# A change to a kernel

A Trainium2 kernel in raw Bass. Each change is traced through the code before it is run; then its result is given, and at the end why.

## The inputs

From the reference program:

~~~python
kernel_name = 'mk_cond_resid_d4_seqx_r8_c07b4d'
~~~

The reference program's inputs, by name, type and shape:

~~~text
x: float32 [32, 32, 256]
itok_B_1_198: int32 [32]
itok_B_0_6: int32 [32]
itok_Bx257_0_4111: int32 [32, 257]
itok_B_37_3939: int32 [32]
itok_B_0_15: int32 [32]
L0_cond_weights: float32 [200, 32, 32]
L1_cond_W: float32 [256, 256]
L1_cond_A: float32 [8, 16, 256]
L1_cond_Bm: float32 [8, 256, 16]
L1_cond_scalings: float32 [8]
L2_cond_Wq: float32 [256, 256]
L2_cond_Wk: float32 [128, 256]
L2_cond_Wv: float32 [128, 256]
L2_cond_Wo: float32 [256, 256]
L2_cond_q_norm_scale: float32 [32]
L2_cond_k_norm_scale: float32 [32]
L2_cond_k_blocks: float32 [4112, 4, 16, 32]
L2_cond_v_blocks: float32 [4112, 4, 16, 32]
L3_cond_W: float32 [16, 256, 256]
L3_cond_b: float32 [16, 256]
~~~

## The kernel

This version passes the check below. Parts that the changes do not touch are left out, as marked.

~~~python
from contextlib import ExitStack
import numpy as np
import concourse.bass as bass
from concourse import mybir
from concourse.alu_op_type import AluOpType as ALU
ACT = mybir.ActivationFunctionType
AX = mybir.AxisListType
F32 = mybir.dt.float32
BF16 = mybir.dt.bfloat16
I32 = mybir.dt.int32
P = 128
B, T, D = 32, 32, 256
KC = D // P
B4 = P // T
NT = B // B4
H, G, HD = 8, 4, 32
GS = H // G
KV = G * HD
BLOCK, WINDOW, NBLK = 16, 128, 257
SLOTS = 257
NPOOL = 16 * NBLK
SCALE = float(D) ** -0.5
EPS = 1e-6
THETA = 10000.0
ADAPTERS, RANK = 8, 16
EXPERTS = 16
NCOND = 200
KEYS = 160
KB = KEYS - P
WB = 11
WROWS = WB * BLOCK
SEQ_U = 11
UNITS = [(0, 11), (11, 11), (22, 10)]
NW = 3
NWI = B * NW
NEW0 = 0
WIN0 = NEW0 + B * T
NROWS = WIN0 + B * WROWS
BIG = 1e30
TURN, PV = 6, 7
KEEP_O, PROJECT, KEEP_X3, LAYER3, RESULT = (PV + i for i in (1, 1, 2, 2, 3))
TAIL = RESULT + 1
AHEAD = 10
TWO_PI_HI = 6.28125
TWO_PI_MID = 0.0019350051879882812
TWO_PI_LO = 2 * np.pi - TWO_PI_HI - TWO_PI_MID
ROUND = 12582912.0
PI_SAFE = 3.1415925
EARLY = ("unit_seq", "unit_blk", "unit_row", "wr_seq", "wr_blk", "wr_row", "in_tile", "quad", "inv")
LATE = ("ident",)
# ... lines 51 to 75 left out
        self.at, self.data, n = {}, [], 0
# ... lines 77 to 86 left out
def program(nc, x, cond, adapter_idx, table, kv_lens, expert_ids, W0, W1, A1, B1, s1, Wq, Wk, Wv, Wo, q_norm, k_norm,
# ... lines 88 to 90 left out
    def sb(name, shape, dt=F32):
        return ctx.enter_context(nc.sbuf_tensor(name, shape, dt))
    def sem(name):
        return ctx.enter_context(nc.semaphore(name))
    with ctx:
        mix_rows = nc.dram_tensor("mix_rows", [B * T, T], F32).ap()
        kv_rows = nc.dram_tensor("kv_rows", [NROWS, 2 * KV], F32).ap()
        cst = sb("cst", [P, cols.width])
        def C(name, parts=P, a=0, b=None):
            lo, hi = cols.at[name]
            return cst[0:parts, lo + a:(hi if b is None else lo + b)]
# ... lines 102 to 110 left out
        AT = sb("AT", [P, KC, P])
        BT = sb("BT", [P, D])
        xin = sb("xin", [P, NT, D])
# ... lines 114 to 129 left out
        warm = sb("warm", [P, 2])
        blk = sb("blk", [P, 3, BLOCK * KV])
        qsq, qcs, qsn = (blk[:, i, :].rearrange("p (n c) -> p n c", n=NT) for i in range(3))
        blkp = sb("blkp", [P, 2, BLOCK * KV])
        lens_i = sb("lens_i", [P, B + 1], I32)
        cond_i = sb("cond_i", [B, 1], I32)
# ... lines 136 to 148 left out
        diag = sb("diag", [P, 4, P])
        hit = sb("hit", [P, B * WB])
        later = sb("later", [P, NWI])
        wr = sb("wr", [P, 4, BLOCK])
        bits_i = sb("bits_i", [P, 4], I32)
        bits = sb("bits", [P, 4])
        rows = sb("rows", [B, 3, WROWS])
        rowA = sb("rowA", [P, B], I32)
        rowB = sb("rowB", [P, NT], I32)
        scal = sb("scal", [P, 1])
        amask = sb("amask", [P, B])
        pos = sb("pos", [P, NT])
        ang = sb("ang", [P, NT, 2, HD // 2])
        turns = sb("turns", [P, NT, 2, HD // 2])
        trig = sb("trig", [P, NT, 2, HD // 2])
        ns = sb("ns", [P, 2, 2, HD])
        rot = sb("rot", [P, 2, 2, NT, HD])
        hi = sb("hi", [P, B])
        sel8 = sb("sel8", [P, NT, B4])
        mask = sb("mask", [P, B, KEYS], BF16)
        kvA_own = sb("kvA", [P, B // 2, 2 * KV])
        over_blkp = blkp[:, :, :].rearrange("p i c -> p (i c)").rearrange("p (b c) -> p b c", c=2 * KV)
        kvA = lambda b, c: kvA_own[:, b, c] if b < B // 2 else over_blkp[:, b - B // 2, c]
        kvB_own = sb("kvB", [P, NT // 2, 2 * KV])
        VBD = xin[:, 0:4, :].rearrange("p n c -> p (n c)").rearrange("p (g b c) -> p g b c", g=2, b=B4)
        kvB = lambda g, c: kvB_own[:, g, c] if g < NT // 2 else xin[:, g, c]
        KT = sb("KT", [P, 2, B4, KEYS])
        QT = sb("QT", [P, NT, B4, GS * T])
        S = sb("S", [P, 2, 2, KEYS])
        pr = sb("pr", [P, 2, 2, B4, KEYS])
        prB = sb("prB", [P, 2, 2, B4, KB])
        nb = sb("nb", [P, 4, 2])
        rs = sb("rs", [P, 8, 2])
        ri = sb("ri", [P, 8, 2])
        PTA = sb("PTA", [P, 3, 2, P])
        PTB = sb("PTB", [P, 2, 2, P])
        oT = sb("oT", [P, 2, B4, GS, T])
        x3T = sb("x3T", [P, 2, KC, P])
        NE = 8
        We_own = sb("We", [P, NE // 2, KC, D])
        over_kvn = kvn[:, :, :].rearrange("p n c -> p (n c)").rearrange("p (e c o) -> p e c o", e=NE // 2, c=KC)
        We = lambda b: (We_own if b % NE < NE // 2 else over_kvn)[:, b % (NE // 2), :, :]
        be = sb("be", [P, 2, D])
        res = nat[:, :, 0, :]
        over_kvA = kvA_own[:, :, :].rearrange("p b c -> p (b c)").rearrange("p (i c) -> p i c", i=2)
        blk_src = [blk[:, 0, :], blk[:, 1, :], blk[:, 2, :], over_kvA[:, 0, :], over_kvA[:, 1, :],
                   kvn[:, :, :].rearrange("p n c -> p (n c)")]
        blk_dst = [blkp[:, 0, :], blkp[:, 1, :], QT[:, :, :, :].rearrange("p n b c -> p (n b c)"),
                   We_own[:, :, :, :].rearrange("p e c o -> p (e c o)"), blk[:, 2, :], over_kvA[:, 0, :]]
        bank = [ctx.enter_context(nc.psum_tensor(f"bank{i}", [P, 512], F32)) for i in range(8)]
        s_cst0 = sem("cst_early_loaded")
        s_cst, s_lens, s_cond, s_adp, s_ids, s_x = (sem(f"{n}_loaded") for n in ("cst", "lens", "cond", "adp", "ids", "x"))
        s_scal, s_norms, s_wo_l, s_wop = (sem(n) for n in ("scal_loaded", "norms_loaded", "wo_loaded", "wo_permuted"))
# ... lines 202 to 205 left out
        s_mixg, s_mixs, s_mixw = sem("mix_gathered"), sem("mix_in_scratch"), sem("mix_loaded")
        s_kn, s_ksin, s_qn, s_qsin, s_pb = (sem(n) for n in ("k_scaled", "k_sines_ready", "q_scaled", "q_sines_ready", "tail_probs_ready"))
        s_bl = [sem(f"blocks_loaded{i}") for i in range(6)]
        s_perm = [sem(f"blocks_permuted{i}") for i in range(6)]
        s_winw = [sem(f"window_written{i}") for i in range(6)]
        s_neww = sem("new_rows_written")
        s_diag, s_brd, s_inr, s_cnt, s_val, s_nrow, s_rowf, s_rowT, s_rowi = (
            sem(n) for n in ("diagonals_ready", "blocks_broadcast", "writers_ready", "overwrites_counted", "valid_ready",
                             "new_row_found", "key_rows_ready", "key_rows_turned", "key_rows_int"))
        s_wt, s_wtA, s_wtD = sem("weights_turned"), sem("weights_kept_act"), sem("weights_kept_dve")
        s_mix = sem("mix_ready")
        s_l0, s_x1A, s_x1D = sem("mix_done"), sem("x1_kept_act"), sem("x1_kept_dve")
        s_xa, s_xas, s_l1, s_x2 = sem("down_done"), sem("down_kept"), sem("layer1_done"), sem("x2_kept")
        s_am = sem("adapter_mask_ready")
        s_kvp, s_kvk, s_qp, s_qk = sem("kv_projected"), sem("kv_kept"), sem("q_projected"), sem("q_kept")
        s_an, s_tr, s_rt = sem("angles_ready"), sem("trig_ready"), sem("rotation_ready")
        s_ss, s_rt2, s_nstep, s_kready, s_qready = (
            sem(n) for n in ("sums_ready", "roots_ready", "norm_step", "k_ready", "q_ready"))
        s_hi, s_dist, s_mask = sem("middles_ready"), sem("distances_ready"), sem("masks_ready")
        dist = lambda g: pr[:, g % 2, g // 2 % 2, :, :]
        s_kvA = [sem(f"kvA_loaded{i}") for i in range(B)]
        s_kvB = [sem(f"kvB_loaded{i}") for i in range(NT)]
        s_kt, s_kta, s_ktb = sem("k_turned"), sem("kA_kept"), sem("kB_kept")
        s_qtr, s_qt = sem("q_turned"), sem("qT_kept")
        s_vbd = sem("v_diagonal_ready")
        s_sc, s_mx, s_exp, s_ri, s_pn = (sem(n) for n in (
            "scores_ready", "max_ready", "exp_ready", "inverse_ready", "probs_ready"))
        s_pt, s_pts, s_pv, s_ot = sem("probs_turned"), sem("probs_kept"), sem("pv_done"), sem("o_kept")
        s_wo, s_x3, s_l3, s_res = sem("wo_done"), sem("x3_kept"), sem("layer3_done"), sem("result_ready")
        s_we = [sem(f"expert_loaded{i}") for i in range(NE)]
        s_be = [sem(f"expert_bias_loaded{i}") for i in range(2)]
        s_out = [sem(f"output_written{i}") for i in range(2)]
        k_heads = lambda h: kvn[:, 4 * h:4 * h + 4, 0:KV].rearrange("p n (h e) -> p n h e", e=HD)
        q_heads = lambda h: qn[:, 4 * h:4 * h + 4, :].rearrange("p n (h e) -> p n h e", e=HD)
        of_half = lambda t, h: t[:, 4 * h:4 * h + 4, :].rearrange("p n (h e) -> p n h e", e=HD)
        k_sq, k_sin = (lambda h: of_half(ksq, h)), (lambda h: of_half(ksn, h))
        q_sq, q_cos, q_sin = (lambda h: of_half(qsq, h)), (lambda h: of_half(qcs, h)), (lambda h: of_half(qsn, h))
        table_of = lambda j, k, h, nh: rot[:, j, k, 4 * h:4 * h + 4, :].unsqueeze(2).broadcast_to([P, 4, nh, HD])
        turned = lambda m: m // B4 * (B4 + 1) + m % B4 + 2
        block = ctx.enter_context(nc.Block())
        pool_k = k_blocks.rearrange("n g o d -> n (g o d)")
        pool_v = v_blocks.rearrange("n g o d -> n (g o d)")
        LOADS = [(u, kv) for u in range(3) for kv in range(2)]
        def permutation(i):
            n = UNITS[LOADS[i][0]][1] * WB
            return (blk_src[i][0:n, :].rearrange("p (g o d) -> p g o d", g=G, o=BLOCK),
                    blk_dst[i][0:n, :].rearrange("p (o g d) -> p g o d", o=BLOCK, g=G))
        out_rows = out.rearrange("b t d -> (b t) d").rearrange("(n p) d -> n p d", p=P)
        @block.sync
        def _(sp):
            sp.dma_start(cond_i[:, :], cond.unsqueeze(1)).then_inc(s_cond, 16)
            sp.dma_start(lens_i[:, 0:B], kv_lens.partition_broadcast(P)).then_inc(s_lens, 16)
            sp.dma_start(cst[:, 0:cols.early], consts[:, 0:cols.early]).then_inc(s_cst0, 16)
            sp.dma_start(nat[:, :, 0, :], W1.rearrange("(c p) d -> p c d", p=P)).then_inc(s_w1, 16)
            for j in range(2):
                sp.dma_start(xin[:, 4 * j:4 * j + 4, :],
                             x.rearrange("b c t -> (b c) t").rearrange("(n p) t -> p n t", p=P)[:, 4 * j:4 * j + 4, :]) \
                    .then_inc(s_x, 16)
            sp.wait_ge(s_mixg, 16)
            sp.dma_start(mix_rows.rearrange("(b c) d -> b (c d)", c=T), mixg).then_inc(s_mixs, 16)
            sp.wait_ge(s_mixs, 16)
            sp.dma_start(mixw[:, :, :], mix_rows.rearrange("(n p) d -> p n d", p=P)).then_inc(s_mixw, 16)
            sp.dma_start(nat[:, 0, 2, :], Wk).then_inc(s_kvw, 16)
            sp.dma_start(nat[:, 1, 2, :], Wv).then_inc(s_kvw, 16)
            sp.dma_start(nat[:, :, 1, :], Wq.rearrange("(c p) d -> p c d", p=P)).then_inc(s_qw, 16)
            for i in (2, 0, 3, 4, 1, 5):
                u, kv = LOADS[i]
                b0, nb_ = UNITS[u]
                n = nb_ * WB
                sp.wait_ge(s_perm[i], 1)
                r0 = WIN0 + b0 * WROWS
                dst = kv_rows[r0:r0 + n * BLOCK, kv * KV:(kv + 1) * KV].rearrange("(p o) c -> p o c", o=BLOCK)
                sp.dma_start(dst, blk_dst[i][0:n, :].rearrange("p (o c) -> p o c", o=BLOCK)).then_inc(s_winw[i], 16)
            for h in range(2):
                sp.wait_ge(s_kready, h + 1)
                r0 = NEW0 + 4 * h * P
                sp.dma_start(kv_rows[r0:r0 + 4 * P, :].rearrange("(j p) c -> p j c", p=P),
                             kvn[:, 4 * h:4 * h + 4, :]).then_inc(s_neww, 16)
            sp.wait_ge(s_ids, 16)
            sp.wait_ge(s_winw[3], 16)
            def expert(b):
                g = b // B4
                if b >= NE:
                    sp.wait_ge(s_l3, (b - NE) // B4 + 1)
                if g >= 2 and b % B4 == 0:
                    sp.wait_ge(s_res, g - 1)
                if b == NE // 2:
                    sp.wait_ge(s_neww, 32)
                e = sp.value_load(ids_i[0:1, b:b + 1], min_val=0, max_val=EXPERTS - 1)
                sp.dma_start(We(b), W3[bass.ds(e, 1), :, :].rearrange("e (c p) o -> p (e c) o", p=P)) \
                    .then_inc(s_we[b % NE], 16)
                sp.dma_start(be[T * (b % B4):T * (b % B4) + T, g % 2, :],
                             b3[bass.ds(e, 1), :].rearrange("e o -> (e o)").partition_broadcast(T)).then_inc(s_be[g % 2], 16)
            for b in range(NE):
                expert(b)
            nxt = NE
            for g in range(NT):
                while nxt < B and (nxt - NE) // B4 <= g and not (nxt % B4 == 0 and nxt // B4 - 1 > g):
                    expert(nxt)
                    nxt += 1
                sp.wait_ge(s_res, g + 1)
                sp.dma_start(out_rows[g], res[:, g % 2, :]).then_inc(s_out[g % 2], 16)
            assert nxt == B
            for j in range(2):
                sp.wait_ge(s_out[j], 16 * NT // 2)
        @block.gpsimd
        def _(pool):
            pool.memset(ones[:, :], 1.0).then_inc(s_set, 1)
            pool.memset(lens_i[:, B:B + 1], 0).then_inc(s_set, 1)
            pool.memset(eps[:, :], EPS).then_inc(s_set, 1)
            pool.wait_ge(s_cond, 16)
            pool.indirect_dma_start(out=mixg, out_offset=None, in_=W0.rearrange("s c d -> s (c d)"),
                                    in_offset=bass.IndirectOffsetOnAxis(ap=cond_i[:, :], axis=0)).then_inc(s_mixg, 16)
            pool.wait_ge(s_tidx, 1)
            table_1 = table.rearrange("b s -> (b s)").unsqueeze(1)
            for u in range(4):
                n = UNITS[u][1] * WB if u < 3 else NWI
                pool.indirect_dma_start(out=tab_i[0:n, u:u + 1], out_offset=None, in_=table_1,
                                        in_offset=bass.IndirectOffsetOnAxis(ap=tidx_i[0:n, u:u + 1], axis=0)).then_inc(s_tab, 16)
            pool.wait_ge(s_wo_l, 16)
            for oc in range(KC):
                pool.tensor_copy(wo_s[:, oc, :].rearrange("p (s g d) -> p g s d", s=GS, g=G),
                                 nat[:, oc, 3, :].rearrange("p (g s d) -> p g s d", g=G, s=GS)).then_inc(s_wop, 1)
            pool.wait_ge(s_tab, 64)
            def load_blocks(i):
                u, kv = LOADS[i]
                n = UNITS[u][1] * WB
                pool.indirect_dma_start(out=blk_src[i][0:n, :], out_offset=None, in_=(pool_k, pool_v)[kv],
                                        in_offset=bass.IndirectOffsetOnAxis(ap=tab_i[0:n, u:u + 1], axis=0)).then_inc(s_bl[i], 16)
            for i in range(5):
                load_blocks(i)
            pool.wait_ge(s_mixs, 16)
            load_blocks(5)
            for i in (0, 1):
                src, dst = permutation(i)
                pool.wait_ge(s_bl[i], 16)
                pool.tensor_copy(dst, src).then_inc(s_perm[i], 1)
            for h in range(2):
                pool.wait_ge(s_kn, h + 1)
                pool.tensor_tensor(k_sin(h), k_heads(h), table_of(1, 1, h, G), ALU.mult).then_inc(s_ksin, 1)
            def gather_b(g):
                pool.indirect_dma_start(out=kvB(g, slice(0, 2 * KV)), out_offset=None, in_=kv_rows,
                                        in_offset=bass.IndirectOffsetOnAxis(ap=rowB[:, g:g + 1], axis=0)) \
                    .then_inc(s_kvB[g], 16)
            def gather_a(b):
                if b % B4 == 0:
                    gather_b(b // B4)
                pool.indirect_dma_start(out=kvA(b, slice(0, 2 * KV)), out_offset=None, in_=kv_rows,
                                        in_offset=bass.IndirectOffsetOnAxis(ap=rowA[:, b:b + 1], axis=0)).then_inc(s_kvA[b], 16)
            pool.wait_ge(s_l0, 4)
            pool.wait_ge(s_rowi, 5)
            for i in range(6):
                pool.wait_ge(s_winw[i], 16)
            pool.wait_ge(s_neww, 32)
            for b in range(AHEAD):
                gather_a(b)
            pool.wait_ge(s_cst0, 16)
            for n in range(B + 2):
                if n % B4 == 3 and n // B4 < NT:
                    g = n // B4
                    pool.wait_ge(s_kvB[g], 16)
                    if g >= 2:
                        pool.wait_ge(s_pv, B4 * (g - 1))
                    pool.tensor_tensor(VBD[:, g % 2, :, :],
                                       kvB(g, slice(KV, 2 * KV)).unsqueeze(1).broadcast_to([P, B4, KV]),
                                       C("quad").unsqueeze(2).broadcast_to([P, B4, KV]), ALU.mult).then_inc(s_vbd, 1)
                if n >= 2:
                    k = n - 2
                    pool.wait_ge(s_ri, k + 1)
                    pool.tensor_tensor(prB[:, k // B4 % 2, :, k % B4, :], pr[:, k // B4 % 2, :, k % B4, P:KEYS],
                                       ri[:, k % 8, :].unsqueeze(2).broadcast_to([P, 2, KB]), ALU.mult).then_inc(s_pb, 1)
                if n + AHEAD < B:
                    gather_a(n + AHEAD)
        @block.scalar
        def _(act):
            act.dma_start(cst[:, cols.early:], consts[:, cols.early:]).then_inc(s_cst, 16)
            act.dma_start(natA[:, :], A1.rearrange("n r d -> (n r) d")).then_inc(s_ab, 16)
            for oc in range(KC):
                act.dma_start(natB[:, oc, :].rearrange("p (n r) -> p n r", r=RANK),
                              B1[:, oc * P:(oc + 1) * P, :].rearrange("n o r -> o n r")).then_inc(s_ab, 16)
            act.dma_start(adp_i[:, :], adapter_idx.partition_broadcast(P)).then_inc(s_adp, 16)
            act.dma_start(scal[:, :], s1.unsqueeze(1).broadcast_to([ADAPTERS, RANK])).then_inc(s_scal, 16)
            for j, w in enumerate((q_norm, k_norm)):
                act.dma_start(ns[:, j, 0, :], w.partition_broadcast(P)).then_inc(s_norms, 16)
            act.dma_start(ids_i[:, :], expert_ids.unsqueeze(0)).then_inc(s_ids, 16)
            act.dma_start(nat[:, :, 3, :], Wo.rearrange("(c p) d -> p c d", p=P)).then_inc(s_wo_l, 16)
            def keep_weights(nth, src, dst):
                act.wait_ge(s_wt, nth)
                act.copy(dst[:, :, :], bank[src][:, :].rearrange("p (c o) -> p c o", c=2)).then_inc(s_wtA, 1)
            keep_weights(1, 0, W1T)
            for h in range(2):
                act.wait_ge(s_l0, 2 * h + 1)
                act.copy(x1T[:, 0, 512 * h:512 * h + 512], bank[(5, 0)[h]][:, :]).then_inc(s_x1A, 1)
            keep_weights(3, 4, WoT)
            for i in (2, 3):
                src, dst = permutation(i)
                act.wait_ge(s_bl[i], 16)
                act.copy(dst, src).then_inc(s_perm[i], 1)
            keep_weights(4, 2, WkvT)
            def distances(g):
                if g == 0:
                    act.wait_ge(s_hi, 1)
                if g >= 4:
                    act.wait_ge(s_mask, g - 3)
                for j in range(B4):
                    act.activation(dist(g)[:, j, :], C("iota"), ACT.Square, bias=hi[:, B4 * g + j:B4 * g + j + 1]) \
                        .then_inc(s_dist, 1)
# ... lines 413 to 415 left out
            act.activation(warm[:, 0:1], eps[:, 0:1], ACT.Sqrt)
            act.wait_ge(s_cst0, 16)
            act.wait_ge(s_cst, 16)
            distances(0)
            distances(1)
            act.wait_ge(s_perm[5], 1)
            for t in range(NT // 2):
                act.wait_ge(s_kvp, t + 1)
                b_ = bank[1 + t][:, :].rearrange("p (j c) -> p j c", j=2)
                act.copy(kvn[:, 2 * t:2 * t + 2, :], b_).then_inc(s_kvk, 1)
                act.activation(ksq[:, 2 * t:2 * t + 2, :], b_[:, :, 0:KV], ACT.Square).then_inc(s_kvk, 1)
                if t % 2:
                    h = t // 2
                    act.wait_ge(s_ss, h + 1)
                    act.activation(rstdk[:, 4 * h:4 * h + 4, :], ssk[:, 4 * h:4 * h + 4, :], ACT.Sqrt,
                                   bias=eps[:, 0:1], scale=1.0 / HD).then_inc(s_rt2, 1)
                    distances(2 + h)
            act.wait_ge(s_perm[0], 1)
            act.wait_ge(s_perm[1], 1)
            act.wait_ge(s_winw[4], 16)
            for t in range(NT // 2):
# ... lines 437 to 440 left out
                if t % 2:
# ... lines 442 to 446 left out
                    act.activation(rstd[:, 4 * h:4 * h + 4, :], ssq[:, 4 * h:4 * h + 4, :], ACT.Sqrt,
                                   bias=eps[:, 0:1], scale=1.0 / HD).then_inc(s_rt2, 1)
                    if h == 0:
                        distances(4)
                        distances(5)
            act.activation(warm[:, 1:2], eps[:, 0:1], ACT.Exp)
            def keep_q(h):
                for i in range(2):
                    act.wait_ge(s_qtr, 2 * h + i + 1)
                    if h == 0 and i == 0:
                        act.wait_ge(s_winw[2], 16)
                    for j in range(2):
                        act.copy(QT[:, 4 * h + 2 * i + j, :, :].rearrange("p b (s t) -> p s b t", s=GS),
                                 bank[((5, 6), (0, 7))[h][i]][:, j * D:j * D + D].rearrange("p (s b t) -> p s b t", s=GS, b=B4)) \
                            .then_inc(s_qt, 1)
            def keep_kb(g):
                act.wait_ge(s_kt, 2 * g + 2)
                if g >= 2:
                    act.wait_ge(s_sc, 2 * B4 * (g - 1))
                act.copy(KT[:, g % 2, :, P:KEYS], bank[1][:, 0:P].rearrange("p (b r) -> p b r", b=B4)).then_inc(s_ktb, 1)
            def keep_probs(seq):
                g, j = divmod(seq, B4 + 1)
                act.wait_ge(s_pt, seq + 1)
                if j == 0:
                    if g >= 2:
                        act.wait_ge(s_pv, B4 * (g - 1))
                    dst = PTB[:, g % 2, :, :]
                else:
                    m = B4 * g + j - 1
                    if m >= 3:
                        act.wait_ge(s_pv, m - 2)
                    dst = PTA[:, m % 3, :, :]
                act.copy(dst, bank[5 + seq % 2][:, 0:2 * P].rearrange("p (u r) -> p u r", u=2)).then_inc(s_pts, 1)
# ... lines 480 to 482 left out
            for n in range(B + TURN):
                if n < B:
                    act.wait_ge(s_mx, 2 * n + 2)
                    if n >= 2 * B4:
                        m = n - 2 * B4
                        act.wait_ge(s_pt, turned(m))
                        act.wait_ge(s_pb, m + 1)
                    for u in range(2):
                        act.activation(pr[:, n // B4 % 2, u, n % B4, :], S[:, n % 2, u, :], ACT.Exp,
# ... lines 492 to 501 left out
        def _(dve):
            ix = [0]
            def step(ins):
                ix[0] += 1
                ins.then_inc(s_ix, 1)
                dve.wait_ge(s_ix, ix[0])
# ... lines 508 to 517 left out
            step(cp(slot[:, :, :], slot_i[:, :, :]))
            dve.wait_ge(s_cst0, 16)
            step(tt(sel[:, 0:3, 0:SEQ_U], slot[:, 0, :].rearrange("p (u b) -> p u b", b=SEQ_U),
                    C("unit_seq").unsqueeze(1).broadcast_to([P, 3, SEQ_U]), ALU.mult))
# ... lines 522 to 529 left out
            step(tt(hi[:, :], lens[:, 0:B], first[:, 0:B], ALU.subtract))
            ts(hi[:, :], hi[:, :], -1.0, (WINDOW - 1) / 2, ALU.mult, ALU.add).then_inc(s_ix, 1)
            ix[0] += 1
            dve.wait_ge(s_ix, ix[0])
# ... lines 534 to 538 left out
            for k in range(2):
                tt(ang[:, :, k, :], pos[:, :].unsqueeze(2).broadcast_to([P, NT, HD // 2]),
                   C("inv").unsqueeze(1).broadcast_to([P, NT, HD // 2]), ALU.mult).then_inc(s_ix, 1)
            ix[0] += 2
            dve.wait_ge(s_ix, ix[0])
# ... lines 544 to 553 left out
            def masks(g):
                dve.wait_ge(s_dist, B4 * (g + 1))
                ts(mask[:, B4 * g:B4 * g + B4, :], dist(g), (WINDOW / 2) ** 2, -BIG, ALU.is_ge, ALU.mult).then_inc(s_mask, 1)
            dve.wait_ge(s_wt, 2)
            cp(AT[:, :, :], bank[1][:, 0:D].rearrange("p (c o) -> p c o", c=KC)).then_inc(s_wtD, 1)
            cp(BT[:, :], bank[1][:, D:2 * D]).then_inc(s_wtD, 1)
            for h in range(2):
# ... lines 561 to 563 left out
                for t in range(4 * h, 4 * h + 4):
                    tt(mix[:, t, :].rearrange("p (q d) -> p q d", q=B4),
                       mixw[:, t, :].unsqueeze(1).broadcast_to([P, B4, T]),
                       C("quad").unsqueeze(2).broadcast_to([P, B4, T]), ALU.mult).then_inc(s_ix, 1)
                ix[0] += 4
                dve.wait_ge(s_ix, ix[0])
                tt(mix[:, n4, :], mix[:, n4, :], ident.unsqueeze(1).broadcast_to([P, 4, P]), ALU.add).then_inc(s_mix, 1)
            dve.wait_ge(s_adp, 16)
            dve.wait_ge(s_scal, 16)
            step(cp(amask[:, :], adp_i[:, :]))
            ts(amask[:, :], amask[:, :], C("adapter"), scal[:, 0:1], ALU.is_equal, ALU.mult).then_inc(s_am, 1)
            def scale_down(h):
                dve.wait_ge(s_xa, h + 1)
                tt(xaT[:, 512 * h:512 * h + 512].rearrange("p (b t) -> p b t", t=T),
                   bank[2 + h][:, :].rearrange("p (b t) -> p b t", t=T),
                   amask[:, 16 * h:16 * h + 16].unsqueeze(2).broadcast_to([P, 16, T]), ALU.mult).then_inc(s_xas, 1)
            def residual(k):
                oc, h = k % 2, k // 2
                dve.wait_ge(s_l1, k + 1)
                if k == 0:
                    dve.wait_ge(s_x1A, 2)
                    dve.wait_ge(s_x1D, 2)
                tt(x2T[:, oc, 512 * h:512 * h + 512], bank[(4, 5, 6, 0)[k]][:, :],
                   x1T[:, oc, 512 * h:512 * h + 512], ALU.add).then_inc(s_x2, 1)
            def permute(i, source_of):
                src, dst = permutation(i)
                dve.wait_ge(s_bl[i], 16)
                dve.wait_ge(s_perm[source_of], 1)
                cp(dst, src).then_inc(s_perm[i], 1)
# ... lines 593 to 598 left out
            for u in range(4):
                n = UNITS[u][1] * WB if u < 3 else NWI
                ts(diag[0:n, u, 0:n], C("ident", n, 0, n), tab[0:n, u:u + 1], None, ALU.mult).then_inc(s_diag, 1)
            for h in range(2):
                dve.wait_ge(s_l0, 2 * h + 2)
# ... lines 604 to 611 left out
            stt(later[0:NWI, :], bank[7][0:NWI, B * WB:B * WB + NWI], tab[0:NWI, 3:4], C("later", NWI),
                ALU.is_equal, ALU.mult).then_inc(s_inr, 1)
            ts(hit[0:NWI, :], bank[7][0:NWI, 0:B * WB], tab[0:NWI, 3:4], None, ALU.is_equal).then_inc(s_inr, 1)
            dve.wait_ge(s_am, 1)
            scale_down(0)
            dve.wait_ge(s_cnt, 1)
            step(stt(wr[0:NWI, 1, :], bank[7][0:NWI, 448:448 + BLOCK], 0.0, wr[0:NWI, 2, :], ALU.is_equal, ALU.mult))
            tt(wr[0:NWI, 3, :], wr[0:NWI, 1, :], wr[0:NWI, 0, :], ALU.mult).then_inc(s_val, 1)
            scale_down(1)
            step(tt(sel[0:B, 1, 0:B], slot[0:B, 1, 0:B], C("ident", B, 0, B), ALU.mult))
# ... lines 622 to 629 left out
            for k in (1, 2, 3):
                ts(bits[0:B, k:k + 1], bits[0:B, k:k + 1], 1.0 / (1 << k), None, ALU.mult).then_inc(s_ix, 1)
            ix[0] += 3
            dve.wait_ge(s_ix, ix[0])
# ... lines 634 to 637 left out
            for kc in range(KC):
                cp(WqT[:, kc, :, :].rearrange("p s (g d) -> p s g d", g=G),
                   bank[3][:, kc * D:(kc + 1) * D].rearrange("p (g s d) -> p s g d", g=G, s=GS)).then_inc(s_wtD, 1)
            dve.wait_ge(s_nrow, 1)
            step(stt(rows[:, 0, :], bank[7][0:B, 0:WROWS], 0.0, C("win_row", B), ALU.is_equal, ALU.mult))
# ... lines 643 to 658 left out
            for j in range(2):
                for k in range(2):
                    for hf in range(2):
                        e = slice(HD // 2 * hf, HD // 2 * hf + HD // 2)
                        tt(rot[:, j, k, :, e], trig[:, :, 1 - k, :],
                           ns[:, j, k, e].unsqueeze(1).broadcast_to([P, NT, HD // 2]), ALU.mult).then_inc(s_rt, 1)
            dve.wait_ge(s_rt, 8)
            nstep = [0]
            def nlink(ins):
                nstep[0] += 1
                ins.then_inc(s_nstep, 1)
                dve.wait_ge(s_nstep, nstep[0])
            def norm_rotate(j, h, nh, heads, sq, cosp, sinp, ss, rr, kept, scaled, sin_done, done):
                def sums():
                    dve.wait_ge(s_kvk if j else s_qk, kept)
                    dve.tensor_reduce(ss[:, 4 * h:4 * h + 4, :], sq, AX.X, ALU.add).then_inc(s_ss, 1)
                def scale():
                    dve.wait_ge(s_rt2, h + 1 if j else h + 3)
                    nlink(dve.reciprocal(rr[:, 4 * h:4 * h + 4, :], rr[:, 4 * h:4 * h + 4, :]))
                    tt(heads, heads, rr[:, 4 * h:4 * h + 4, :].unsqueeze(3).broadcast_to([P, 4, nh, HD]), ALU.mult).then_inc(scaled, 1)
                def cosines():
                    dve.wait_ge(scaled, h + 1)
                    nlink(tt(cosp, heads, table_of(j, 0, h, nh), ALU.mult))
                def sines():
                    if j == 0:
                        tt(sinp, heads, table_of(0, 1, h, nh), ALU.mult).then_inc(sin_done, 1)
                def add_halves():
                    e0, e1 = slice(0, HD // 2), slice(HD // 2, HD)
                    dve.wait_ge(sin_done, h + 1)
                    tt(heads[:, :, :, e0], cosp[:, :, :, e0], sinp[:, :, :, e1], ALU.add).then_inc(s_nstep, 1)
                    tt(heads[:, :, :, e1], cosp[:, :, :, e1], sinp[:, :, :, e0], ALU.add).then_inc(s_nstep, 1)
                    nstep[0] += 2
                    dve.wait_ge(s_nstep, nstep[0])
                    dve.sem_inc(done, 1)
# ... lines 693 to 697 left out
            SUMS, BY_ROOT, COS, SIN, ADD = range(5)
# ... lines 699 to 704 left out
            for q in range(B4):
                ts(rowB[T * q:T * q + T, :], bank[7][0:KB, 240:240 + B].rearrange("p (n b) -> p n b", b=B4)[:, :, q],
                   1.0, None, ALU.subtract).then_inc(s_rowi, 1)
            k_part[0][ADD]()
# ... lines 709 to 718 left out
            q_part[0][COS]()
            q_part[0][SIN]()
            q_part[0][ADD]()
            q_part[1][SUMS]()
            for g in range(NT // 2, NT):
                masks(g)
            def keep_k(g):
                dve.wait_ge(s_kt, 2 * g + 1)
                if g >= 2:
                    dve.wait_ge(s_sc, 2 * B4 * (g - 1))
                cp(KT[:, g % 2, :, 0:P], bank[1][:, :].rearrange("p (b r) -> p b r", b=B4)).then_inc(s_kta, 1)
            q_part[1][BY_ROOT]()
            q_part[1][COS]()
            q_part[1][SIN]()
            q_part[1][ADD]()
            keep_k(0)
            dve.wait_ge(s_mask, NT)
            def normalise(n):
                dve.wait_ge(s_exp, 2 * n + 2)
                dve.reciprocal(ri[:, n % 8, :], rs[:, n % 8, :]).then_inc(s_ri, 1)
                dve.wait_ge(s_ri, n + 1)
                for u in range(2):
                    e_ = pr[:, n // B4 % 2, u, n % B4, 0:P]
                    ts(e_, e_, ri[:, n % 8, u:u + 1], None, ALU.mult).then_inc(s_pn, 1)
            for n in range(B + TAIL):
                if n < B:
                    if n >= 2:
                        dve.wait_ge(s_exp, 2 * n - 2)
                    for u in range(2):
                        dve.wait_ge(s_sc, 2 * n + u + 1)
                        dve.tensor_tensor_reduce(S[:, n % 2, u, :], bank[2 + (2 * n + u) % 3][:, 0:KEYS], mask[:, n, :],
                                                 -SCALE, 3e38, ALU.add, ALU.min, nb[:, n % 4, u:u + 1]).then_inc(s_mx, 1)
                k = n - KEEP_O
                if 0 <= k < B and k % B4 == B4 - 1:
                    g = k // B4
                    dve.wait_ge(s_pv, k + 1)
                    if g >= 2:
                        dve.wait_ge(s_wo, g - 1)
                    cp(oT[:, g % 2, :, :, :].rearrange("p b s t -> p b (s t)"),
                       bank[0][:, 0:D].rearrange("p (b c) -> p b c", b=B4)).then_inc(s_ot, 1)
                if 2 <= n < B + 2:
                    normalise(n - 2)
                if n % B4 == 0 and n // B4 + 1 < NT:
                    keep_k(n // B4 + 1)
                k = n - KEEP_X3
                if 0 <= k < B and k % B4 == B4 - 1:
                    g = k // B4
                    dve.wait_ge(s_wo, g + 1)
                    if g >= 2:
                        dve.wait_ge(s_l3, g - 1)
                    tt(x3T[:, g % 2, :, :], bank[7][:, 0:D].rearrange("p (c r) -> p c r", c=KC),
                       x2T[:, :, g * P:(g + 1) * P], ALU.add).then_inc(s_x3, 1)
                k = n - RESULT
                if 0 <= k < B and k % B4 == B4 - 1:
                    g = k // B4
                    dve.wait_ge(s_l3, g + 1)
                    dve.wait_ge(s_be[g % 2], 16 * B4 * (g // 2 + 1))
                    if g >= 2:
                        dve.wait_ge(s_out[g % 2], 16 * (g // 2))
                    tt(res[:, g % 2, :], bank[7][:, D:2 * D], be[:, g % 2, :], ALU.add).then_inc(s_res, 1)
        @block.tensor
        def _(pe):
            mm, tr = pe.matmul, pe.transpose
            pe.wait_ge(s_cst, 16)
            def turn_square(j, src, m, waits):
                for s, v in waits:
                    pe.wait_ge(s, v)
                for kc in range(KC):
                    for oc in range(KC):
                        c0 = kc * D + oc * P
                        i_ = tr(bank[j][:, c0:c0 + P], src[:, oc, m, kc * P:(kc + 1) * P], ident)
                i_.then_inc(s_wt, 1)
# ... lines 791 to 797 left out
            for h in range(2):
                pe.wait_ge(s_mix, h + 1)
                pe.wait_ge(s_x, 16 * (h + 1)) if h == 0 else pe.wait_ge(s_x, 32)
                if h == 0:
                    pe.wait_ge(s_x, 32)
# ... lines 803 to 817 left out
            def down(h):
                pe.wait_ge(s_x1A, h + 1)
                pe.wait_ge(s_x1D, h + 1)
                for kc in range(KC):
                    i_ = mm(bank[2 + h][:, :], AT[:, kc, :], x1T[:, kc, 512 * h:512 * h + 512], start=(kc == 0), stop=(kc == KC - 1))
                i_.then_inc(s_xa, 1)
# ... lines 824 to 832 left out
            pe.wait_ge(s_inr, 2)
            mm(bank[7][0:NWI, 448:448 + BLOCK], later[0:NWI, :], wr[0:NWI, 2, :], start=True, stop=True).then_inc(s_cnt, 1)
            def layer1(k):
                oc, h = k % 2, k // 2
                o = bank[(4, 5, 6, 0)[k]]
                for kc in range(KC):
                    mm(o[:, :], W1T[:, kc, oc * P:(oc + 1) * P], x1T[:, kc, 512 * h:512 * h + 512], start=(kc == 0), stop=False)
                pe.wait_ge(s_xas, h + 1)
                mm(o[:, :], BT[:, oc * P:(oc + 1) * P], xaT[:, 512 * h:512 * h + 512], start=False, stop=True).then_inc(s_l1, 1)
            def project_kv(h):
                pe.wait_ge(s_x2, 2 * (h + 1))
                pe.wait_ge(s_xas, 2)
                for t in range(4 * h, 4 * h + 4):
                    for kc in range(KC):
                        i_ = mm(bank[1 + t // 2][:, (t % 2) * D:(t % 2) * D + D], x2T[:, kc, t * P:(t + 1) * P], WkvT[:, kc, :],
                                start=(kc == 0), stop=(kc == KC - 1))
                    if t % 2:
                        i_.then_inc(s_kvp, 1)
# ... lines 851 to 866 left out
            tr(bank[7][:, 200:200 + B], rows[:, 1, 0:P], ident[0:B, 0:B])
            tr(bank[7][0:KB, 240:240 + B], rows[:, 1, P:KEYS], ident[0:B, 0:B]).then_inc(s_rowT, 1)
            layer1(3)
            project_kv(1)
# ... lines 871 to 880 left out
            def turn_q(h):
                pe.wait_ge(s_qready, h + 1)
                for i in range(2):
                    for j in range(2):
                        for c in range(GS):
                            i_ = tr(bank[((5, 6), (0, 7))[h][i]][:, j * D + c * P:j * D + c * P + P],
                                    qn[:, 4 * h + 2 * i + j, c * KV:(c + 1) * KV], ident)
                    i_.then_inc(s_qtr, 1)
            def turn_ka(g):
                if g >= 1:
                    pe.wait_ge(s_ktb, g)
                else:
                    pe.wait_ge(s_kvk, NT)
                for j in range(B4):
                    b = B4 * g + j
                    pe.wait_ge(s_kvA[b], 16)
                    i_ = tr(bank[1][:, j * P:(j + 1) * P], kvA(b, slice(0, KV)), ident)
                i_.then_inc(s_kt, 1)
            def turn_kb(g):
                pe.wait_ge(s_kta, g + 1)
                pe.wait_ge(s_kvB[g], 16)
                tr(bank[1][:, 0:P], kvB(g, slice(0, KV)), ident).then_inc(s_kt, 1)
            def scores(n):
                g, j = divmod(n, B4)
# ... lines 905 to 908 left out
                for u in range(2):
# ... lines 910 to 912 left out
                    for k in range(2):
                        h = slice(HD * (2 * u + k), HD * (2 * u + k) + HD)
                        i_ = mm(bank[2 + i % 3][GS * T * k:GS * T * k + GS * T, 0:KEYS], QT[h, g, j, :], KT[h, g % 2, j, :],
                                start=True, stop=True)
                    i_.then_inc(s_sc, 1)
            def turn_probs(seq):
                g, j = divmod(seq, B4 + 1)
                if j == 0:
                    pe.wait_ge(s_pb, B4 * (g + 1))
                else:
                    pe.wait_ge(s_pn, 2 * (B4 * g + j))
                if seq >= 2:
                    pe.wait_ge(s_pts, seq - 1)
                else:
                    pe.wait_ge(s_qt, NT // 2)
                for u in range(2):
                    src = prB[:, g % 2, u, :, :].rearrange("p b r -> p (b r)") if j == 0 else pr[:, g % 2, u, j - 1, 0:P]
                    i_ = tr(bank[5 + seq % 2][:, u * P:(u + 1) * P], src, ident)
                i_.then_inc(s_pt, 1)
            def pv(n):
                g, j = divmod(n, B4)
                pe.wait_ge(s_pts, g * (B4 + 1) + j + 2)
                if j == 0:
                    if g:
                        pe.wait_ge(s_ot, g)
                    else:
                        pe.wait_ge(s_qt, NT)
                pe.wait_ge(s_vbd, g + 1)
                for k in range(G):
                    o = bank[0][HD * k:HD * k + HD, j * GS * T:(j + 1) * GS * T]
                    c = slice(GS * T * (k % 2), GS * T * (k % 2) + GS * T)
                    v = slice(KV + HD * k, KV + HD * k + HD)
                    mm(o, kvA(n, v), PTA[:, n % 3, k // 2, c], start=True, stop=False)
                    i_ = mm(o, VBD[:, g % 2, j, HD * k:HD * k + HD], PTB[:, g % 2, k // 2, c], start=False, stop=True)
                i_.then_inc(s_pv, 1)
            def project(g):
                pe.wait_ge(s_ot, g + 1)
                if g:
                    pe.wait_ge(s_res, g)
                else:
                    pe.wait_ge(s_qt, NT)
                for oc in range(KC):
                    for s in range(GS):
                        i_ = mm(bank[7][:, oc * P:(oc + 1) * P], WoT[:, s, oc * P:(oc + 1) * P], oT[:, g % 2, :, s, :],
                                start=(s == 0), stop=(s == GS - 1))
                i_.then_inc(s_wo, 1)
            def layer3(g):
                pe.wait_ge(s_x3, g + 1)
                o = bank[7][:, D:2 * D]
                for kc in range(KC):
                    mm(o[:, kc * P:(kc + 1) * P], x3T[:, g % 2, kc, :], ident, start=(kc == 0), stop=False, skip_group_check=True)
                for j in range(B4):
                    b = B4 * g + j
                    pe.wait_ge(s_we[b % NE], 16 * (b // NE + 1))
                    for kc in range(KC):
                        i_ = mm(o[T * j:T * j + T, :], x3T[:, g % 2, kc, T * j:T * j + T], We(b)[:, kc, :],
                                start=False, stop=(kc == KC - 1), skip_group_check=True)
                i_.then_inc(s_l3, 1)
            for h in range(2):
# ... lines 972 to 975 left out
            for n in range(B + TAIL):
                if n + 1 < B:
                    scores(n + 1)
                if n % B4 == 0 and n // B4 + 1 < NT:
                    turn_ka(n // B4 + 1)
                if n % B4 == 1 and n // B4 + 1 < NT:
                    turn_kb(n // B4 + 1)
                m = n - TURN
# ... lines 984 to 989 left out
                k = n - PROJECT
                if 0 <= k < B and k % B4 == B4 - 1:
                    project(k // B4)
                k = n - LAYER3
                if 0 <= k < B and k % B4 == B4 - 1:
                    layer3(k // B4)
_INS = ["x", "itok_B_1_198", "itok_B_0_6", "itok_Bx257_0_4111", "itok_B_37_3939", "itok_B_0_15", "L0_cond_weights",
# ... lines 997 to 999 left out
def kernel(**inputs):
# ... lines 1001 to 1004 left out
    for name in _INS:
        a = np.ascontiguousarray(inputs[name])
        arrays[f"in_{name}"] = a
        args.append(nc.dram_tensor(f"in_{name}", a.shape, mybir.dt.from_np(a.dtype), kind="ExternalInput").ap())
    c = Columns().data
    arrays["in_consts"] = c
    args.append(nc.dram_tensor("in_consts", c.shape, F32, kind="ExternalInput").ap())
    args.append(nc.dram_tensor("out", (B, T, D), F32, kind="ExternalOutput").ap())
# ... lines 1013 to 1016 left out
~~~

## The check

Each version is built for the chip and then run in the instruction-level simulator with its race detector on. The run must end, and the outputs must be finite and agree with the reference within bounds. A version can fail by a data race, a semaphore race, a deadlock, NaN or inf, wrong values, a read of memory that it has not written, or a refusal by the build. The simulator fills memory that was never written with NaN and refuses most reads of bytes that still belong to an earlier tile.

## Change 1, to the kernel above

~~~diff
--- before.py
+++ after.py
@@ -170,8 +170,7 @@
         over_blkp = blkp[:, :, :].rearrange("p i c -> p (i c)").rearrange("p (b c) -> p b c", c=2 * KV)
         kvA = lambda b, c: kvA_own[:, b, c] if b < B // 2 else over_blkp[:, b - B // 2, c]
         kvB_own = sb("kvB", [P, NT // 2, 2 * KV])
-        VBD = xin[:, 0:4, :].rearrange("p n c -> p (n c)").rearrange("p (g b c) -> p g b c", g=2, b=B4)
-        kvB = lambda g, c: kvB_own[:, g, c] if g < NT // 2 else xin[:, g, c]
+        kvB = lambda g, c, r=slice(0, P): kvB_own[r, g, c] if g < NT // 2 else xin[r, g, c]
         KT = sb("KT", [P, 2, B4, KEYS])
         QT = sb("QT", [P, NT, B4, GS * T])
         S = sb("S", [P, 2, 2, KEYS])
@@ -227,7 +226,6 @@
         s_kvB = [sem(f"kvB_loaded{i}") for i in range(NT)]
         s_kt, s_kta, s_ktb = sem("k_turned"), sem("kA_kept"), sem("kB_kept")
         s_qtr, s_qt = sem("q_turned"), sem("qT_kept")
-        s_vbd = sem("v_diagonal_ready")
         s_sc, s_mx, s_exp, s_ri, s_pn = (sem(n) for n in (
             "scores_ready", "max_ready", "exp_ready", "inverse_ready", "probs_ready"))
         s_pt, s_pts, s_pv, s_ot = sem("probs_turned"), sem("probs_kept"), sem("pv_done"), sem("o_kept")
@@ -283,6 +281,8 @@
                              kvn[:, 4 * h:4 * h + 4, :]).then_inc(s_neww, 16)
             sp.wait_ge(s_ids, 16)
             sp.wait_ge(s_winw[3], 16)
+            for b in range(AHEAD):
+                sp.wait_ge(s_kvA[b], 16)
             def expert(b):
                 g = b // B4
                 if b >= NE:
@@ -357,25 +357,8 @@
             for i in range(6):
                 pool.wait_ge(s_winw[i], 16)
             pool.wait_ge(s_neww, 32)
-            for b in range(AHEAD):
+            for b in range(B):
                 gather_a(b)
-            pool.wait_ge(s_cst0, 16)
-            for n in range(B + 2):
-                if n % B4 == 3 and n // B4 < NT:
-                    g = n // B4
-                    pool.wait_ge(s_kvB[g], 16)
-                    if g >= 2:
-                        pool.wait_ge(s_pv, B4 * (g - 1))
-                    pool.tensor_tensor(VBD[:, g % 2, :, :],
-                                       kvB(g, slice(KV, 2 * KV)).unsqueeze(1).broadcast_to([P, B4, KV]),
-                                       C("quad").unsqueeze(2).broadcast_to([P, B4, KV]), ALU.mult).then_inc(s_vbd, 1)
-                if n >= 2:
-                    k = n - 2
-                    pool.wait_ge(s_ri, k + 1)
-                    pool.tensor_tensor(prB[:, k // B4 % 2, :, k % B4, :], pr[:, k // B4 % 2, :, k % B4, P:KEYS],
-                                       ri[:, k % 8, :].unsqueeze(2).broadcast_to([P, 2, KB]), ALU.mult).then_inc(s_pb, 1)
-                if n + AHEAD < B:
-                    gather_a(n + AHEAD)
         @block.scalar
         def _(act):
             act.dma_start(cst[:, cols.early:], consts[:, cols.early:]).then_inc(s_cst, 16)
@@ -740,6 +723,10 @@
                 for u in range(2):
                     e_ = pr[:, n // B4 % 2, u, n % B4, 0:P]
                     ts(e_, e_, ri[:, n % 8, u:u + 1], None, ALU.mult).then_inc(s_pn, 1)
+                if n >= 2 * B4:
+                    dve.wait_ge(s_pt, n // B4 * (B4 + 1) - 2 * B4 - 1)
+                tt(prB[:, n // B4 % 2, :, n % B4, :], pr[:, n // B4 % 2, :, n % B4, P:KEYS],
+                   ri[:, n % 8, :].unsqueeze(2).broadcast_to([P, 2, KB]), ALU.mult).then_inc(s_pb, 1)
             for n in range(B + TAIL):
                 if n < B:
                     if n >= 2:
@@ -937,13 +924,19 @@
                         pe.wait_ge(s_ot, g)
                     else:
                         pe.wait_ge(s_qt, NT)
-                pe.wait_ge(s_vbd, g + 1)
                 for k in range(G):
-                    o = bank[0][HD * k:HD * k + HD, j * GS * T:(j + 1) * GS * T]
                     c = slice(GS * T * (k % 2), GS * T * (k % 2) + GS * T)
                     v = slice(KV + HD * k, KV + HD * k + HD)
-                    mm(o, kvA(n, v), PTA[:, n % 3, k // 2, c], start=True, stop=False)
-                    i_ = mm(o, VBD[:, g % 2, j, HD * k:HD * k + HD], PTB[:, g % 2, k // 2, c], start=False, stop=True)
+                    mm(bank[0][HD * k:HD * k + HD, j * GS * T:(j + 1) * GS * T], kvA(n, v), PTA[:, n % 3, k // 2, c],
+                       start=True, stop=False)
+                if n:
+                    pe.wait_ge(s_pv, n)
+                for k in range(G):
+                    c = slice(GS * T * (k % 2), GS * T * (k % 2) + GS * T)
+                    v = slice(KV + HD * k, KV + HD * k + HD)
+                    r = slice(T * j, T * j + T)
+                    i_ = mm(bank[0][HD * k:HD * k + HD, j * GS * T:(j + 1) * GS * T], kvB(g, v, r), PTB[r, g % 2, k // 2, c],
+                            start=False, stop=True)
                 i_.then_inc(s_pv, 1)
             def project(g):
                 pe.wait_ge(s_ot, g + 1)
~~~

### Trace

1. The diff, hunk by hunk.
 - Allocation: `VBD` over `xin[:, 0:4]` goes; `kvB` gains a partition argument `r`.
 - Semaphores: `s_vbd` goes.
 - SP: ten waits on `s_kvA[0..9]` before the expert loads.
 - Pool: all 32 `gather_a` calls at once; the loop with the VBD product, the prB product and paced gathers goes.
 - DVE: `normalise` gains a wait on `s_pt` and the prB product, incrementing `s_pb`.
 - PE `pv`: the VBD wait goes; four full-height matmuls come first, then `pe.wait_ge(s_pv, n)`, then four matmuls over 32 rows of `kvB` and `PTB` into bank 0.

2. Does the 32-row product equal the VBD one? `rowB[T*q:T*q+T, :]` fills rows 32q..32q+31 with batch q of the group, so `kvB(g)` holds batch j's 32 tail keys in rows 32j..32j+31. VBD was that buffer times `quad`, broadcast over four column blocks; the mask's values are in left-out lines, but a block-diagonal mask is what its use needs. `PTB` is the transpose of `prB[:, g % 2, u]` flattened as (b r) with KB = 32, so its row 32j+r is key r of batch j. Contracting rows 32j..32j+31 keeps the one nonzero block. For j=0, rows 0..31; for j=3, rows 96..127. The values agree.

3. Are the operands legal? lhsT is [32, 32] and rhs [32, 64], both starting at partition 32j; the output starts at 32k. The Trainium skill's TensorE page requires the row tile to match the SBUF start and the column tile the PSUM start, at 0/32/64/96. Every (32j, 32k) qualifies. `scores` already takes K=32 operands at 0, 32, 64 and 96.

4. Does accumulation survive the reorder? For n=0 the firsts write quadrants 0..3, columns 0..63, with `start=True`; the seconds add at the same columns and quadrants. A `start=True` clears bits over its bank and the quadrants it writes, so first k touches quadrant k alone, and no other open group lies there. At n=1 the firsts clear the bits for columns 0..63 too, but those groups are finished and the data stays. At n=31, columns 192..255, the same. Four groups are now open in one bank, in different quadrants; the PSUM page calls such groups independent. Whether the group check is equally fine-grained is not settled by a printed line; `layer3` passes `skip_group_check=True`, but there a full-height group is continued over partial partitions.

5. Can two row tiles write bank 0 at once? The seconds of n-1 use rows 32(j-1), the seconds of n rows 32j, and both write quadrant k. The added wait closes that pair: `s_pv` reaches n only when the last second of pv(n-1) completes, and matmuls complete in program order. For n=1 the value is 1, for n=31 it is 31; the increments precede the wait in the same stream, so it cannot hang. A first spans all 128 rows and the seconds beside it 32, so the two are not row tiles of one tiling mode. First k=3 beside second k=0 differ in column tile and quadrant, which the PSUM page allows. Across a group, `pe.wait_ge(s_ot, g)` adds a further order.

6. With `s_vbd` gone, who orders pv's read of `kvB`? `turn_kb(g)` has `pe.wait_ge(s_kvB[g], 16)` on the same queue, for g=1 at n=1, for g=7 at n=25, while pv of a group is seven iterations or so behind its scores. The call for g=0 lies in left-out lines before the loop; scores(0) needs its KT tail. `PTB` is covered by `pe.wait_ge(s_pts, g*5+j+2)`: for g=0, j=0 the value 2 covers seq 0 and seq 1. Its reuse still waits `s_pv >= 4(g-1)` in `keep_probs`, and that increment sits on the last second.

7. Do the early gathers overwrite live data? kvA 0..15 lie in `kvA_own`, aliased by block sources 3, 4 and destination 5; kvA 16..31 lie in `blkp`, destinations 0 and 1. Pool waits all six `s_winw` first, and each follows its permutation and its store. kvB 4..7 lie in `xin[:, 4:8]`, last used by layer 0; `pool.wait_ge(s_l0, 4)` precedes. Indices: `s_rowi >= 5` is four rowB increments plus, in left-out lines, rowA. No destination repeats among the 40 gathers, so the old pacing protected no slot.

8. Does the SP stall form a cycle? The gathers need `s_winw`, `s_neww`, `s_l0` and `s_rowi`; SP issues those stores earlier in its stream, and the printed producers need no expert weights. Ten waits are met, then `expert(0)` runs. Each `s_kvA[b]` gets one increment of 16, so a second reader causes no ambiguity.

9. prB on DVE. RAW: `s_exp >= 2n+2` covers pr, `s_ri >= n+1` covers ri. Operands start at partition 0 with shape [P, 2, 32]. Reuse: slot n//4 % 2 was last transposed by seq 5(g-2), which raises `s_pt` to 5g-9. The formula at n=8 gives 10-9 = 1; at n=16, 20-9 = 11; at n=31, 35-9 = 26. All match. Intermediate n in a group reuse the same bound.

10. Could that wait deadlock? normalise(8) runs in DVE iteration 10, after the max of scores(10), which PE issues in iteration 9. turn_probs(0) serves m=0 around PE iteration 7 and needs `s_pb >= 4`, from normalise(3) in DVE iteration 5. For n=28, DVE iteration 30 needs seq 25, near PE iteration 27. The cycle stays open.

11. Who protects `pr` and `ri` now? ACT waits `s_pb >= m+1` with m = n-8 before exp(n), so pr is not overwritten before the DVE tail product. reciprocal(n) reuses `ri[n % 8]` after `s_exp >= 2n+2`, and exp(n) has waited for the product of n-8. Both close. `s_pb` has one incrementing engine, in order; its values run 1..32.

12. Weighing: the gathers, the moved product and all counts close. The riskiest new access is the 32-row accumulation into bank 0 across row tiles; `pe.wait_ge(s_pv, n)` closes it between items, and within one the full-height and the 32-row matmuls are not of one tiling mode. A residual doubt stays over how strictly the checker treats full-height against 32-row tiles and four open groups. The forecast is a pass.

Verdict before the run: it passes the check (chance of passing: 77 in 100).

### Result

The version passed the check. It also gave the right result on a Trainium2 chip.

## Why change 1 passed

A near version failed with a data race:

~~~text
PsumBankConflict: PSUM bank conflict (core 0): PE WRITE(bank0) and the earlier PE WRITE(bank0) both use PSUM bank 0, partitions 0-31, and nothing orders them: the earlier instruction is PE instruction #177 and engine PE is only synchronized with PE instructions through #175. PSUM collision: two Tensor Engine matmuls from different row tiles (stationary operands at SBUF partitions 0 and 32, tiling mode 32x32) write the same PSUM bank quadrant (partitions 0-31 and 0-31) without ordering. The PE array runs different row tiles of one tiling mode concurrently; on trn2 this is NRT error 1004 (PSUM_COLLISION) at 4 or more fp32 columns per matmul and silently wrong sums at 1-2 columns.
[cut]
~~~

From that version to this one:

~~~diff
--- before.py
+++ after.py
@@ -926,10 +926,16 @@
                         pe.wait_ge(s_qt, NT)
                 for k in range(G):
-                    o = bank[0][HD * k:HD * k + HD, j * GS * T:(j + 1) * GS * T]
+                    c = slice(GS * T * (k % 2), GS * T * (k % 2) + GS * T)
+                    v = slice(KV + HD * k, KV + HD * k + HD)
+                    mm(bank[0][HD * k:HD * k + HD, j * GS * T:(j + 1) * GS * T], kvA(n, v), PTA[:, n % 3, k // 2, c],
+                       start=True, stop=False)
+                if n:
+                    pe.wait_ge(s_pv, n)
+                for k in range(G):
                     c = slice(GS * T * (k % 2), GS * T * (k % 2) + GS * T)
                     v = slice(KV + HD * k, KV + HD * k + HD)
                     r = slice(T * j, T * j + T)
-                    mm(o, kvA(n, v), PTA[:, n % 3, k // 2, c], start=True, stop=False)
-                    i_ = mm(o, kvB(g, v, r), PTB[r, g % 2, k // 2, c], start=False, stop=True)
+                    i_ = mm(bank[0][HD * k:HD * k + HD, j * GS * T:(j + 1) * GS * T], kvB(g, v, r), PTB[r, g % 2, k // 2, c],
+                            start=False, stop=True)
                 i_.then_inc(s_pv, 1)
             def project(g):
~~~

The place most easily broken is the accumulation into bank 0 in `pv`. The four tail matmuls take their stationary operand from 32 rows, `r = slice(T * j, T * j + T)`, so consecutive items use different row tiles (0, then 32, then 64, then 96) while each `k` writes the same quadrant.

The rule is on the Trainium skill's PSUM page and in the message: different row tiles of one tiling mode must not write one bank and quadrant without ordering. Issue order on the queue does not supply that ordering.

The near version had the same tail matmul, but within a group none of its semaphore waits covered the previous item's tail matmuls. Its message names stationary partitions 0 and 32, bank 0, partitions 0-31. The pair is likely the `k = 0` tail of item 0 and that of item 1; the message does not name items.

The version here adds `if n:` and `pe.wait_ge(s_pv, n)`. The increment sits on the last tail matmul of each item, so the value n means that item n-1's tails have completed: 1 for item 1, 31 for item 31. The full-height matmuls were also moved ahead of the wait; they span all 128 rows. The diff makes both edits together, so the wait without the reordering was not run.

The simulator found no conflict, and the chip run separately gave the right result.

The trace in hindsight. Step 5 decided it: it named the row-tile pair and the line `pe.wait_ge(s_pv, n)` that orders it; that pair left unordered is the near version's fault.

Step 10 miscounts twice. "around PE iteration 7": `m = n - TURN` with `TURN` 6 puts m=0 at iteration 6. "near PE iteration 27": seq 25 opens group 5, so m=20 and the iteration is 26. Both are earlier than stated, so the absence of a cycle stands; the calls that use `m` are in left-out lines.

Steps 2 (the `quad` values), 6 (the first `turn_kb`) and 7 (rowA's increment) also rest on left-out lines. Step 12's doubt about full-height against 32-row matmuls and four open groups is settled for this order of issue: the checker accepted it, and the chip result was right.

To carry over. When a matmul is cut to a slice of rows that moves from item to item while its output stays in the same PSUM bank and quadrant, check that a wait or an explicit drain orders the different row tiles of one tiling mode, since program order on TensorE does not.
